# A change to a kernel

A Trainium2 kernel in raw Bass. Each change is traced through the code before it is run; then its result is given, and at the end why.

## The inputs

From the reference program:

~~~python
kernel_name = 'mk_conv_attn_hybrid_d2_conv_nchw384_r4_2e5aeb'
~~~

The reference program's inputs, by name, type and shape:

~~~text
x: float32 [32, 96, 32, 32]
L0_conv_qkv_w: float32 [96, 288]
L0_conv_proj_w: float32 [96, 96]
L0_conv_proj_b: float32 [96]
L0_conv_ln_g: float32 [96]
L0_conv_ln_b: float32 [96]
L0_conv_fc1_w: float32 [96, 384]
L0_conv_fc1_b: float32 [384]
L0_conv_fc2_w: float32 [384, 96]
L0_conv_fc2_b: float32 [96]
L1_attn_Wk: float32 [96, 96]
L1_attn_Wq: float32 [96, 96]
L1_attn_Wv: float32 [96, 96]
L1_attn_Wp: float32 [96, 96]
L1_attn_bp: float32 [96]
L1_ffn_W1: float32 [384, 96]
L1_ffn_b1: float32 [384]
L1_ffn_W2: float32 [96, 384]
L1_ffn_b2: float32 [96]
~~~

## The kernel

This version passes the check below. Parts that the changes do not touch are left out, as marked.

~~~python
import concourse.bass as bass
from concourse import mybir
from contextlib import ExitStack
import math
FP32 = mybir.dt.float32
BF16 = mybir.dt.bfloat16
U32 = mybir.dt.uint32
ALU = mybir.AluOpType
ACT = mybir.ActivationFunctionType
AX = mybir.AxisListType
BATCH, C, SIDE = 32, 96, 32
L = SIDE * SIDE
P = 128
TILES = L // P
BANK = 512
# ... lines 16 to 19 left out
HEADS, HD = 6, C // 6
# ... lines 21 to 24 left out
STACK = 6 * HD
# ... lines 26 to 28 left out
NEG = -1.0e30
# ... lines 30 to 34 left out
def _above(sem_wait, sem, value):
    if not isinstance(value, int) or value > 0:
        sem_wait(sem, value)
def _constants(nc, ctx):
    def sb(name, shape, dt=FP32):
        return ctx.enter_context(nc.sbuf_tensor(name, shape, dt))
    w = {}
    w["ident"] = sb("ident", [P, P])
    w["ident_bf"] = sb("ident_bf", [P, P], BF16)
    w["mask_queries"] = sb("mask_queries", [P, P], BF16)
# ... lines 45 to 62 left out
def prepare(nc, w, A):
    ctx = ExitStack()
    with ctx:
        def sb(name, shape, dt=FP32):
            return ctx.enter_context(nc.sbuf_tensor(name, shape, dt))
        def sem(name):
            return ctx.enter_context(nc.semaphore(name))
# ... lines 70 to 95 left out
        bank = [ctx.enter_context(nc.psum_tensor(f"prep{i}", [P, BANK], FP32)) for i in range(8)]
# ... lines 97 to 121 left out
        with nc.Block() as block:
# ... lines 123 to 129 left out
            def _(pool):
# ... lines 131 to 134 left out
                link(pool.affine_select(out=w["ident"][:, :], in_=w["ident"][:, :], compare_op=ALU.not_equal,
                                        fill=1.0, base=0, pattern=[[-1, P]], channel_multiplier=1), 2)
                link(pool.memset(w["ident_bf"][:, :], 0.0), 3)
                link(pool.affine_select(out=w["ident_bf"][:, :], in_=w["ident_bf"][:, :], compare_op=ALU.not_equal,
                                        fill=1.0, base=0, pattern=[[-1, P]], channel_multiplier=1), 4)
                link(pool.memset(w["mask_queries"][:, :], 0.0), 5)
                link(pool.affine_select(out=w["mask_queries"][:, :], in_=w["mask_queries"][:, :],
                                        compare_op=ALU.is_ge, fill=NEG, base=0, pattern=[[-1, P]],
                                        channel_multiplier=1), 6)
                n = 6
                for name, size, value in (("group_mean", GN_CH, 1.0 / GN_CH),
# ... lines 146 to 148 left out
                    link(pool.affine_select(out=v, in_=v, compare_op=ALU.is_ge, fill=0.0, base=0,
                                            pattern=[[-size, C // size], [0, size]], channel_multiplier=1), n + 2)
                    link(pool.affine_select(out=v, in_=v, compare_op=ALU.is_ge, fill=0.0, base=size - 1,
                                            pattern=[[size, C // size], [0, size]], channel_multiplier=-1), n + 3)
                    n += 3
                link(pool.memset(w["centre"][:, :], -1.0 / C), n + 1)
                link(pool.affine_select(out=w["centre"][:, :], in_=w["centre"][:, :], compare_op=ALU.not_equal,
                                        fill=1.0 - 1.0 / C, base=0, pattern=[[-1, C]], channel_multiplier=1), n + 2)
                assert n + 2 == MADE
            @block.vector
            def _(dve):
# ... lines 160 to 170 left out
                link(dve.tensor_scalar(g_fc1[:, :], fc1_raw[:, :], lng[:, 0:1], None, ALU.mult))
# ... lines 172 to 185 left out
                link(dve.tensor_reduce(s1[:, :], w1_t[:, 0:GROUPS * gs1].rearrange("p (g n) -> p g n", n=gs1),
                                       AX.X, ALU.add))
                link(dve.tensor_reduce(s2[:, :, :], w2_t[:, :, 0:GROUPS * gs2].rearrange("p k (g n) -> p k g n", n=gs2),
                                       AX.X, ALU.add))
                link(dve.tensor_reduce(sp2[:, :], s2[:, :, :].rearrange("p k g -> p g k"), AX.X, ALU.add))
# ... lines 191 to 205 left out
            def _(pe):
# ... lines 207 to 218 left out
                for k in range(CHUNKS):
                    mm = pe.transpose(bank[7][:, k * C:(k + 1) * C], w2_raw[:, k * P:(k + 1) * P], idn[0:C, 0:C])
                mm.then_inc(products, 1)
# ... lines 222 to 227 left out
def _pipeline(eng, body, items, stages, unroll, ahead=0):
    first = -(-(stages + 2) // unroll) * unroll
    count = (items - ahead - first) // unroll
    last = first + count * unroll
    def peeled(i):
        body(i, i % unroll, i // unroll, lambda s: 0 <= i - s < items)
    for i in range(-ahead, first):
        peeled(i)
    with eng.Fori(0, count) as k:
        for r in range(unroll):
            body(k * unroll + (first + r), r, k + first // unroll, lambda s: True)
    for i in range(last, items + stages - 1):
        peeled(i)
def _dmas(lap, slot, back, slots):
    return (lap + ((slot - back) // slots + 1)) * 16
def conv_block(nc, w, x_in, x1, rows):
    with ExitStack() as ctx:
        def sb(name, shape, dt=FP32):
            return ctx.enter_context(nc.sbuf_tensor("cb_" + name, shape, dt))
        def sem(name):
            return ctx.enter_context(nc.semaphore("cb_" + name))
        X = sb("x", [C, 2, L])
        XR = sb("x_again", [C, 2, L])
        X1 = sb("x1", [C, 2, L])
        XS = sb("xs", [C, 2, L])
# ... lines 253 to 256 left out
        QKV = sb("qkv", [P, 2, TILES, 4 * C])
# ... lines 258 to 264 left out
        KH = sb("k_hat", [P, 2, TILES, C])
        XN = sb("xn", [P, 2, TILES, C])
# ... lines 267 to 272 left out
        OH = sb("o_hat", [P, TILES, C])
        AM = sb("attn_matrix", [C, C])
        MM = sb("query_matrix", [C, C])
        XNT = sb("xn_t", [C, L])
        OHT = sb("o_hat_t", [C, L])
# ... lines 278 to 286 left out
        def part(slot, n):
            return PK[:, slot, :, :].bitcast(BF16).rearrange("p r (m d) -> p r m d", d=HD)[:, :, n:n + 6:5, :]
        pq, pt, pf, po = (ctx.enter_context(nc.psum_tensor("cb_ps_" + n, [P, 2 * BANK], FP32))
                          for n in ("qkv", "turn", "hidden", "out"))
        KV, M_, G_ = po[0:C, 0:C], po[0:C, C:2 * C], po[0:C, 2 * C:2 * C + 3]
# ... lines 292 to 300 left out
        S = {n: sem(n) for n in names}
        def halves(ps):
            return ps[:, :].rearrange("p (a n) -> p a n", a=2)[:, :, 0:4 * C]
        with nc.Block() as block:
            @block.sync
            def _(sp):
                def body(i, r, lap, on):
                    if on(-1):
                        _above(sp.wait_ge, S["xs_ready"], i)
                        sp.dma_start(X[:, (r + 1) % 2, :], x_in[i + 1]).then_inc(x_loaded[(r + 1) % 2], 16)
                    if on(3):
                        _above(sp.wait_ge, S["x1_ready"], i - 4)
# ... lines 313 to 326 left out
            def _(dve):
                def body(i, r, lap, on):
                    q = (r + 1) % 2
                    if on(5):
                        dve.wait_ge(S["a_copied"], TILES * (i - 4))
                        dve.tensor_reduce(AVS[:, :], ASQ[:, :, :], AX.X, ALU.add).then_inc(S["a_sums"], 1)
                    if on(2):
                        dve.wait_ge(S["kv_done"], i - 1)
                        dve.tensor_tensor(AM[:, :], KV, w["head_blocks"][:, :], ALU.mult).then_inc(S["a_ready"], 1)
                    if on(3):
                        dve.wait_ge(S["o_squares"], i - 2)
                        dve.tensor_reduce(OS[:, :], OSQ[:, :, :].rearrange("p t (h d) -> p (t h) d", d=LIN_DIM),
                                          AX.X, ALU.add).then_inc(S["o_sums"], 1)
                        dve.wait_ge(S["o_roots"], i - 2)
                        _above(dve.wait_ge, S["ohat_ready"], i - 3)
                        dve.reciprocal(OI[:, :], OR[:, :]).then_inc(S["o_scale"], 1)
                    if on(0):
                        _above(dve.wait_ge, S["xs_ready"], i)
# ... lines 345 to 347 left out
                        dve.scalar_tensor_tensor(out=GV[:, 0:1], in0=GS[:, 0:1], scalar=GS[:, 0:1], in1=GS[:, 2:3],
                                                 op0=ALU.mult, op1=ALU.subtract).then_inc(S["gn_var"], 1)
# ... lines 350 to 352 left out
                    if on(5):
                        dve.wait_ge(S["a_roots"], i - 4)
                        _above(dve.wait_ge, S["v_ready"], i - 6)
                        dve.reciprocal(ASC[:, q, :], AVR[:, :]).then_inc(S["a_scale"], 1)
                        dve.wait_ge(S["a_scale"], i - 4)
                        _above(dve.wait_ge, S["mid_ready"], i - 5)
                        dve.tensor_tensor(AQK[:, :, :, :].rearrange("p (t j) s d -> p t (j s d)", j=HEADS),
                                          AQKV[:, q, :, 0:2 * C], _bcast(ASC[:, q, :], 2, 2 * C),
                                          ALU.mult).then_inc(S["qk_ready"], 1)
# ... lines 362 to 365 left out
                    if on(1):
                        dve.wait_ge(S["squares"], 2 * i)
                        dve.tensor_reduce(VS[:, :], SQ[:, :, 2 * C:3 * C], AX.X, ALU.add)
                        dve.tensor_reduce(NS[:, :, :],
                                          SQ[:, :, 0:2 * C].rearrange("p t (h d) -> p t h d", d=LIN_DIM),
                                          AX.X, ALU.add).then_inc(S["norm_sums"], 1)
# ... lines 372 to 375 left out
                        dve.tensor_tensor(XN[:, q, :, :], QKV[:, q, :, 3 * C:4 * C], _bcast(XRS[:, :], 2, C),
                                          ALU.mult).then_inc(S["xn_ready"], 1)
                        dve.tensor_tensor(KH[:, q, :, :].rearrange("p t (h d) -> p t h d", d=LIN_DIM),
                                          QKV[:, q, :, C:2 * C].rearrange("p t (h d) -> p t h d", d=LIN_DIM),
                                          _bcast(KR[:, :, :], 3, LIN_DIM), ALU.mult).then_inc(S["khat_ready"], 1)
                    if on(-1):
                        dve.wait_ge(x_loaded[q], _dmas(lap, r, -1, 2))
                        for a in range(2):
                            dve.bn_stats(STATS[:, a, :], X[:, q, a * BANK:(a + 1) * BANK]).then_inc(S["bn_parts"], 1)
                        dve.wait_ge(S["bn_parts"], 2 * i + 4)
                        _above(dve.wait_ge, S["g_done"], i + 1)
                    if on(3):
                        dve.wait_ge(S["out_done"], i - 2)
                        dve.wait_ge(xr_loaded[q], _dmas(lap, r, 3, 2))
                        _above(dve.wait_ge, x1_stored[q], _dmas(lap, r, 5, 2))
                        _above(dve.wait_ge, S["a_psum"], TILES * (i - 4))
                        dve.scalar_tensor_tensor(out=X1[:, q, :], in0=po[0:C, :], scalar=w["out_bias"][:, 0:1],
                                                 in1=XR[:, q, :], op0=ALU.add, op1=ALU.add).then_inc(S["x1_ready"], 1)
                    if on(-1):
                        dve.bn_aggr(MV[:, 0:2], STATS[:, :, :]).then_inc(S["bn_done"], 1)
                        dve.wait_ge(S["bn_done"], i + 2)
                        dve.scalar_tensor_tensor(out=MV[:, 2:3], in0=MV[:, 0:1], scalar=MV[:, 0:1], in1=MV[:, 1:2],
                                                 op0=ALU.mult, op1=ALU.add).then_inc(S["mv_ready"], 1)
                    if on(2):
                        dve.wait_ge(S["u_done"], i - 1)
                        dve.wait_ge(S["qv_ready"], i - 1)
                        _above(dve.wait_ge, S["ohat_ready"], i - 2)
                        dve.scalar_tensor_tensor(out=O[:, :, :].rearrange("p (a t) c -> p a (t c)", a=2),
                                                 in0=QV[:, r, :, :].rearrange("p (a t) c -> p a (t c)", a=2),
                                                 scalar=0.5, in1=halves(pf), op0=ALU.mult,
                                                 op1=ALU.add).then_inc(S["o_ready"], 1)
                    if on(0):
# ... lines 408 to 410 left out
                        _above(dve.wait_ge, S["u_done"], i - 1)
                        dve.tensor_scalar(XS[:, r, :], X[:, r, :], GS[:, 0:1], GV[:, 2:3], ALU.subtract,
                                          ALU.mult).then_inc(S["xs_ready"], 1)
                _pipeline(dve, body, BATCH, 7, 2, ahead=1)
            @block.gpsimd
            def _(pool):
                def body(i, r, lap, on):
                    q = (r + 1) % 2
                    if on(3):
                        pool.wait_ge(S["o_scale"], i - 2)
                        _above(pool.wait_ge, S["oht_psum"], i - 3)
                        pool.tensor_tensor(OH[:, :, :].rearrange("p t (h d) -> p (t h) d", d=LIN_DIM),
                                           O[:, :, :].rearrange("p t (h d) -> p (t h) d", d=LIN_DIM),
                                           _bcast(OI[:, :], 2, LIN_DIM), ALU.mult).then_inc(S["ohat_ready"], 1)
                    if on(5):
                        pool.wait_ge(S["a_scale"], i - 4)
                        _above(pool.wait_ge, rows_stored[q], _dmas(lap, r, 7, 2))
                        v = PK[:, q, :, PW:PW + HD].bitcast(FP32).rearrange("p (t j) d -> p t j d", j=HEADS)
                        pool.tensor_tensor(v, AQKV[:, q, :, 2 * C:3 * C].rearrange("p t (j d) -> p t j d", d=HD),
                                           _bcast(_bcast(ASC[:, q, :], 2, HEADS), 3, HD),
                                           ALU.mult).then_inc(S["v_ready"], 1)
                        pool.wait_ge(S["high_ready"], i - 4)
                        _above(pool.wait_ge, S["low_ready"], i - 5)
                        pool.tensor_tensor(AR1[:, :, :, :], AQK[:, :, :, :], part(q, 0),
                                           ALU.subtract).then_inc(S["rest_ready"], 1)
                    if on(1):
                        pool.wait_ge(S["norm_roots"], 2 * i)
                        pool.tensor_tensor(QV[:, q, :, :].rearrange("p t (h d) -> p t h d", d=LIN_DIM),
                                           QKV[:, q, :, 2 * C:3 * C].rearrange("p t (h d) -> p t h d", d=LIN_DIM),
                                           _bcast(NR[:, q, :, 0:8], 3, LIN_DIM), ALU.mult).then_inc(S["qv_ready"], 1)
# ... lines 441 to 445 left out
            def _(act):
                def body(i, r, lap, on):
# ... lines 448 to 461 left out
                    if on(1):
                        for t in range(TILES):
                            act.wait_ge(S["qkv_psum"], 8 * (i - 1) + t + 1)
                            act.activation(QKV[:, q, t, :], pq[:, (t % 2) * BANK:(t % 2) * BANK + 4 * C],
# ... lines 466 to 473 left out
                    if on(5):
                        act.wait_ge(S["qk_ready"], i - 4)
                        _above(act.wait_ge, rows_stored[q], _dmas(lap, r, 7, 2))
# ... lines 477 to 486 left out
                    if on(2):
                        for k in range(CHUNKS):
                            for a in range(2):
                                act.wait_ge(S["fc1_psum"], 6 * (i - 2) + 2 * k + a + 1)
                                act.activation(HT[:, r, k, a * BANK:(a + 1) * BANK], pf[:, a * BANK:(a + 1) * BANK],
                                               ACT.Silu, bias=w["fc1_bias"][:, k:k + 1]).then_inc(S["hid_ready"], 1)
                    if on(4):
                        for t in range(TILES):
                            act.wait_ge(S["a_psum"], TILES * (i - 4) + t + 1)
                            if t == 0:
                                _above(act.wait_ge, S["v_ready"], i - 5)
                                _above(act.wait_ge, S["a_sums"], i - 4)
                            act.activation(AQKV[:, r, t, :], pq[:, (t % 2) * BANK:(t % 2) * BANK + 3 * C], ACT.Copy)
                            act.activation(ASQ[:, t, :], pq[:, (t % 2) * BANK + 3 * C:(t % 2) * BANK + 4 * C],
# ... lines 501 to 503 left out
            def _(pe):
                def hidden(i, k):
                    for a in range(2):
                        if k:
                            pe.wait_ge(S["hid_ready"], 6 * (i - 2) + 2 * k + a - 1)
                        pe.matmul(pf[:, a * BANK:(a + 1) * BANK], w["fc1"][:, k * P:(k + 1) * P],
                                  XNT[:, a * BANK:(a + 1) * BANK], start=True, stop=True).then_inc(S["fc1_psum"], 1)
                def body(i, r, lap, on):
                    q = (r + 1) % 2
                    if on(2):
                        pe.wait_ge(S["xn_ready"], i - 1)
                        _above(pe.wait_ge, S["oht_ready"], i - 3)
                        for t in range(TILES):
                            mm = pe.transpose(pt[0:C, t * P:(t + 1) * P], XN[:, r, t, :], w["ident"][:, :])
                        mm.then_inc(S["xnt_psum"], 1)
# ... lines 519 to 521 left out
                    if on(2):
                        for t in range(TILES):
                            mm = pe.matmul(KV, KH[:, r, t, :], QKV[:, r, t, 2 * C:3 * C], start=(t == 0),
                                           stop=(t == TILES - 1))
                        mm.then_inc(S["kv_done"], 1)
# ... lines 527 to 530 left out
                    if on(1):
                        pe.wait_ge(S["xs_ready"], i)
                        for t in range(TILES):
# ... lines 534 to 539 left out
                            pe.matmul(pq[:, (t % 2) * BANK:(t % 2) * BANK + 4 * C], XS[:, q, t * P:(t + 1) * P],
# ... lines 541 to 545 left out
                    if on(3):
# ... lines 547 to 549 left out
                        for t in range(TILES):
                            mm = pe.transpose(pt[0:C, t * P:(t + 1) * P], OH[:, t, :], w["ident"][:, :])
                        mm.then_inc(S["oht_psum"], 1)
                    if on(2):
                        pe.wait_ge(S["xnt_ready"], i - 1)
                        _above(pe.wait_ge, S["o_ready"], i - 2)
                        hidden(i, 0)
                    if on(3):
                        if on(2):
                            pe.wait_ge(S["m_ready"], i - 1)
                        for a in range(2):
                            half = slice(a * BANK, (a + 1) * BANK)
                            for k in range(CHUNKS):
                                pe.matmul(po[0:C, half], w["fc2"][:, k, :], HT[:, q, k, half], start=(k == 0),
                                          stop=False)
                            if a == 0:
                                pe.wait_ge(S["oht_ready"], i - 2)
                            mm = pe.matmul(po[0:C, half], w["proj"][:, :], OHT[:, half], start=False, stop=True)
                        mm.then_inc(S["out_done"], 1)
                    if on(2):
                        hidden(i, 1)
                        hidden(i, 2)
                    if on(4):
                        for t in range(TILES):
                            if t >= 2:
                                pe.wait_ge(S["a_copied"], 8 * (i - 4) + t - 1)
                            elif on(1):
                                pe.wait_ge(S["qkv_copied"], 8 * (i - 1) + t + 7)
                            elif on(5):
                                pe.wait_ge(S["a_copied"], 8 * (i - 5) + t + 7)
                            pe.matmul(pq[:, (t % 2) * BANK:(t % 2) * BANK + 4 * C], X1[:, r, t * P:(t + 1) * P],
                                      w["w_attn"][:, :], start=True, stop=True).then_inc(S["a_psum"], 1)
                    if on(2):
                        pe.wait_ge(S["m_ready"], i - 1)
                        pe.wait_ge(S["hid_ready"], 6 * (i - 1))
                        for t in range(TILES):
                            c0 = (t // 4) * BANK + (t % 4) * C
                            mm = pe.matmul(pf[:, c0:c0 + C], XS[:, r, t * P:(t + 1) * P], MM[:, :], start=True,
                                           stop=True)
                        mm.then_inc(S["u_done"], 1)
                _pipeline(pe, body, BATCH, 7, 2)
def _score_units():
    half = TILES // 2
    units = [[(kb, kb, 1) for kb in range(half)], [(kb, kb, 1) for kb in range(half, TILES)]]
    units += [[(kb, half, half)] for kb in range(half)]
    units += [[(kb, kb + 1, half - 1 - kb), (TILES - 2 - kb, TILES - 1 - kb, kb + 1)] for kb in range(half - 1)]
    return units
def _quarter(qb):
    half = TILES // 2
    return qb if qb < half else TILES - 1 - qb
def causal_attention(nc, w, rows, att):
    scale = C ** -0.5
    UNITS = _score_units()
# ... lines 603 to 622 stand in the diff
            return ctx.enter_context(nc.sbuf_tensor("at_" + name, shape, dt))
        def pb(name, shape, dt=FP32):
            return ctx.enter_context(nc.psum_tensor("at_ps_" + name, shape, dt))
        def sem(name):
            return ctx.enter_context(nc.semaphore("at_" + name))
        ST = sb("stacks", [P, SLOTS, TILES, PACK], U32)
        SPREAD = sb("spread", [P, SLOTS, 2, TILES, P], BF16)
        TURNED = sb("turned", [P, SLOTS, 2, TILES, P], BF16)
# ... lines 631 to 647 stand in the diff
        max_ps = bank[:, 2 * P:2 * P + P // 2].bitcast(BF16)
        out_ps = bank[:, 0:2 * P].rearrange("p (t d) -> p t d", d=VW)
        loaded = [sem(f"loaded{i}") for i in range(SLOTS)]
# ... lines 651 to 657 stand in the diff
        dst = att.rearrange("b l (j d) -> (b l j) d", d=HD).rearrange("(h t p) d -> h p t d", t=TILES, p=P)
        with nc.Block() as block:
            @block.sync
            def _(sp):
                def body(i, r, lap, on):
                    if on(0):
                        _above(sp.wait_ge, S["spread"], i)
                        sp.dma_start(ST[:, r, :, :], src[i]).then_inc(loaded[r], 16)
                    if on(1):
                        q = (r - 1) % SLOTS
                        if not on(0):
                            sp.wait_ge(S["spread"], i)
                        sp.dma_start_transpose(TURNED[:, q, :, :, :].rearrange("p m t n -> p (m t) n"),
                                               SPREAD[:, q, :, :, :].rearrange("p m t n -> p (m t n)")
                                               ).then_inc(turned_in[q], 16)
                    if on(6):
                        q = (r - 6) % SLOTS
                        sp.wait_ge(S["out_ready"], i - 5)
                        sp.dma_start(dst[i - 6][:, 0:HALF, :], AT[:, q, 0:HALF, :]).then_inc(stored[q], 16)
                        sp.dma_start(dst[i - 6][:, HALF:TILES, :], AT[:, q, TILES - 1:HALF - 1:-1, :]
                                     ).then_inc(stored[q], 16)
                _pipeline(sp, body, NHEADS, 7, SLOTS)
                for r in range(SLOTS):
                    sp.wait_ge(stored[r], 2 * 16 * (NHEADS // SLOTS))
            @block.gpsimd
            def _(pool):
                pool.memset(V[:, :, :, HD:VW], 0.0).then_inc(S["zeros_set"], 1)
                pool.wait_ge(S["zeros_set"], 1)
                pool.memset(V[:, :, :, HD:HD + 1], 1.0)
                pool.memset(SPREAD[:, :, :, :, STACK:P], 0.0).then_inc(S["ends_set"], 1)
                pool.wait_ge(S["ends_set"], 1)
                pool.memset(SPREAD[:, :, 0, :, STACK:STACK + 2], 1.0)
# ... lines 690 to 703 stand in the diff
                        _above(pool.wait_ge, turned_in[r], _dmas(lap, r, SLOTS, SLOTS))
                        v = ST[:, r, :, PW:PW + HD].bitcast(FP32)
                        pool.tensor_tensor(V[:, r, :, 0:HD], v, ONE[:, :, :].broadcast_to([P, TILES, HD]), ALU.mult)
                        k, q = ST[:, r, :, 0:PW], ST[:, r, :, PW + HD:PACK]
                        ks, qs = (SPREAD[:, r, m, :, 0:STACK].bitcast(U32) for m in range(2))
                        h = HD // 2
                        pool.tensor_copy(ks[:, :, 0:3 * h], k)
                        pool.tensor_copy(ks[:, :, 3 * h:5 * h], k[:, :, 0:2 * h])
                        pool.tensor_copy(ks[:, :, 5 * h:6 * h], k[:, :, 0:h])
                        pool.tensor_copy(qs[:, :, 0:3 * h].rearrange("p t (m d) -> p t m d", m=3),
                                         q[:, :, 0:h].rearrange("p t (m d) -> p t m d", m=1)
                                         .broadcast_to([P, TILES, 3, h]))
                        pool.tensor_copy(qs[:, :, 3 * h:5 * h].rearrange("p t (m d) -> p t m d", m=2),
# ... lines 717 to 722 stand in the diff
                def turn_max(h, slot):
                    pe.wait_ge(S["max_parts"], h + 1)
                    _above(pe.wait_ge, S["out_ready"], h - 2)
                    pe.transpose(max_ps[:, :], MP[:, slot % 2, :], w["ident_bf"][:, :]
                                 ).then_inc(S["max_turned"], 1)
                def turn_out(h, turned):
                    pe.wait_ge(S["out_copied"], h + 1)
                    _above(pe.wait_ge, S["out_ready"], h)
                    if turned:
                        pe.wait_ge(S["max_copied"], h + 3)
                    for a in range(2):
                        mm = pe.transpose(bank[:, a * P:(a + 1) * P], OT[:, a * P:(a + 1) * P], w["ident"][:, :])
# ... lines 735 to 751 stand in the diff
                    _above(pe.wait_ge, S["probs"], NU * h + u - KBANKS + 1)
                    bank_k, c0 = (slot * NU + u) % KBANKS, 0
                    for kb, q0, n in UNITS[u]:
                        mm = pe.matmul(pk[:, bank_k, c0:c0 + n * P], KT[:, slot, kb * P:(kb + 1) * P],
                                       QT[:, slot, q0 * P:(q0 + n) * P], start=(c0 == 0), stop=True,
                                       skip_group_check=True)
                        c0 += n * P
                    mm.then_inc(S["k_scores"], 1)
                def values(h, slot, v):
                    u = (v + DIAG) % NU
                    if u < DIAG:
                        pe.wait_ge(S["masked"], h + 1)
                    else:
# ... lines 765 to 771 stand in the diff
                            row, col = VW * _quarter(qb), P * (qb // HALF)
                            mm = pe.matmul(pv[row:row + VW, col:col + P], V[:, slot, kb, :],
                                           probs[:, c0:c0 + P],
                                           start=(v == 0), stop=True, skip_group_check=True)
                            c0 += P
# ... lines 777 to 797 stand in the diff
                def body(i, r, lap, on):
                    for u in range(NU):
                        back, k = 3 - (u - LAG) // NU, (u - LAG) % NU
                        if on(back):
                            h, slot = i - back, (r - back) % SLOTS
                            act.wait_ge(S["k_scores"], NU * h + k + 1)
                            if k < DIAG:
                                if k == 0:
# ... lines 806 to 813 stand in the diff
                            act.wait_ge(S["max_turned"], i - 2)
# ... lines 815 to 821 stand in the diff
                        if u == OUT_COPY and on(5):
                            act.wait_ge(S["values"], NU * (i - 4))
                            act.activation(OT[:, :], pv[:, :], ACT.Copy).then_inc(S["out_copied"], 1)
# ... lines 825 to 839 stand in the diff
                            dve.wait_ge(S["recip"], i - 4)
# ... lines 841 to 852 stand in the diff
    LIMIT = QB - QEPS
    REST = BATCH - GROUPS * GB
    with ExitStack() as ctx:
        def sb(name, shape, dt=FP32):
            return ctx.enter_context(nc.sbuf_tensor("ff_" + name, shape, dt))
        def sem(name):
            return ctx.enter_context(nc.semaphore("ff_" + name))
        AR = sb("att_rows", [P, 2, TILES, C])
        X1 = sb("x1", [C, 2, L])
        AT = sb("att_t", [C, L])
        X2 = sb("x2", [C, GB, L])
        SQ = sb("squares", [P, TILES, C])
        VS = sb("var_sums", [P, TILES])
        VR = sb("var_roots", [P, TILES])
        SCALE = sb("scale", [P, TILES])
        XN = sb("xn", [P, 2, TILES, C])
        XNT = sb("xn_t", [C + 1, L])
        Y1 = sb("hidden", [P, GB, CHUNKS, L])
        Y2 = sb("ffn", [C, GB, L])
        OUT = sb("out", [C, 2, L])
        G1, G2 = sb("max1", [P, GB * CHUNKS]), sb("max2", [C, GB])
        ROW = sb("row_of_ones", [1, P])
        M1, M2 = sb("group_max1", [P, 4]), sb("group_max2", [C, 4])
        pt, py, pc, pf = (ctx.enter_context(nc.psum_tensor("ff_ps_" + n, [P, 2 * BANK], FP32))
                          for n in ("turn", "out", "centred", "hidden"))
        xc = pc[:, :].rearrange("p (a n) -> p a n", a=2)[:, :, 0:4 * C]
        a_loaded = [sem(f"att_loaded{i}") for i in range(2)]
        x_loaded = [sem(f"x1_loaded{i}") for i in range(2)]
        stored = [sem(f"stored{i}") for i in range(2)]
        names = ("ones_set att_turned att_copied y_done x2_ready xc_done squares var_sums var_roots scale xn_ready "
                 "xn_turned xnt_ready y1_psum y1_copied y1_max max1 all_max1 scale1 gelu h_ready y2_psum y2_ready "
                 "y2_max max2 all_max2 scale2 limited out_ready").split()
        S = {n: sem(n) for n in names}
        def groups(eng, body):
            body(0, lambda j: j, GB)
            with eng.Fori(1, GROUPS) as g:
                body(g, lambda j: g * GB + j, GB)
            body(GROUPS, lambda j: GROUPS * GB + j, REST)
        def first(g):
            return isinstance(g, int) and g == 0
        with nc.Block() as block:
            @block.sync
            def _(sp):
                def load(j, entry):
                    sp.dma_start(AR[:, j % 2, :, :], att[entry].rearrange("(t p) c -> p t c", p=P)
                                 ).then_inc(a_loaded[j % 2], 16)
                    sp.dma_start(X1[:, j % 2, :], x1[entry]).then_inc(x_loaded[j % 2], 16)
                def body(g, n, size):
                    for j in range(GB):
                        if not first(g):
                            sp.wait_ge(S["out_ready"], n(j + 1) - GB)
                            sp.dma_start(y_out[n(j) - GB], OUT[:, j % 2, :]).then_inc(stored[j % 2], 16)
# ... lines 905 to 918 left out
            def _(pe):
                pe.wait_ge(S["ones_set"], 2)
                def body(g, n, size):
                    full = size == GB
                    def hidden(j, k):
                        for a in range(2):
                            if k or j:
                                pe.wait_ge(S["y1_copied"], 6 * n(j) + 2 * k + a - 1)
                            pe.matmul(pf[:, a * BANK:(a + 1) * BANK], w["w1"][:, k * P:(k + 1) * P],
                                      XNT[:, a * BANK:(a + 1) * BANK], start=True, stop=True
# ... lines 929 to 934 left out
                    def spread_max(M, name, all_name, g):
                        parts = M.shape[0]
                        pe.wait_ge(S[name], 2 * g + 2)
                        pe.matmul(pc[0:parts, BANK:BANK + 1], ROW[:, 0:parts], M[0:1, 1:2], start=True, stop=True
                                  ).then_inc(S[all_name], 1)
                    for j in range(size + 2):
                        if full and j >= 2:
                            pe.wait_ge(S["xn_ready"], n(j - 1))
                            for t in range(TILES):
                                mm = pe.transpose(pt[0:C, t * P:(t + 1) * P], XN[:, j % 2, t, :], w["ident"][:, :])
                            mm.then_inc(S["xn_turned"], 1)
                        if full and 1 <= j <= size:
                            pe.wait_ge(S["x2_ready"], n(j))
                            for t in range(TILES):
                                c0 = (t // 4) * BANK + (t % 4) * C
                                mm = pe.matmul(pc[:, c0:c0 + C], X2[:, j - 1, t * P:(t + 1) * P], w["centre"][:, :],
                                               start=True, stop=True)
                            mm.then_inc(S["xc_done"], 1)
                        if j < size:
# ... lines 954 to 956 left out
                            for t in range(TILES):
                                mm = pe.transpose(pt[0:C, t * P:(t + 1) * P], AR[:, j % 2, t, :], w["ident"][:, :])
                            mm.then_inc(S["att_turned"], 1)
                        if j == 0 and not first(g):
# ... lines 961 to 964 left out
                        if j < size:
# ... lines 966 to 968 left out
                            elif not first(g):
                                pe.wait_ge(S["y2_ready"], n(0) - 1)
                            for a in range(2):
                                half = slice(a * BANK, (a + 1) * BANK)
                                mm = pe.matmul(py[0:C, half], w["wp"][:, :], AT[:, half], start=True, stop=True)
                            mm.then_inc(S["y_done"], 1)
                        if j == 0 and not first(g):
# ... lines 976 to 983 left out
                    for j in range(size):
# ... lines 985 to 987 left out
                        for k in range(CHUNKS):
                            pe.wait_ge(S["h_ready"], 3 * n(j) + k + 1)
                            for a in range(2):
                                half = slice(a * BANK, (a + 1) * BANK)
                                mm = pe.matmul(banks[0:C, half], w["w2"][:, k, :], Y1[:, j, k, half], start=(k == 0),
                                               stop=(k == CHUNKS - 1))
                        mm.then_inc(S["y2_psum"], 1)
                groups(pe, body)
            @block.scalar
            def _(act):
                def body(g, n, size):
                    full = size == GB
                    for j in range(size + 2):
# ... lines 1001 to 1013 left out
                        if full and j >= 2:
                            for k in range(CHUNKS):
                                for a in range(2):
                                    act.wait_ge(S["y1_psum"], 6 * n(j - 2) + 2 * k + a + 1)
                                    act.activation(Y1[:, j - 2, k, a * BANK:(a + 1) * BANK],
                                                   pf[:, a * BANK:(a + 1) * BANK], ACT.Copy
# ... lines 1020 to 1033 left out
            def _(dve):
                dve.memset(ROW[:, :], 1.0).then_inc(S["ones_set"], 1)
                dve.memset(XNT[C:C + 1, :], 1.0).then_inc(S["ones_set"], 1)
                def group_scale(g, entry, peak, maxima, M, name, all_name, scale_name):
                    dve.wait_ge(S[peak], entry)
                    dve.tensor_reduce(M[:, 0:1], maxima[:, :], AX.X, ALU.max).then_inc(S[name], 1)
                    dve.wait_ge(S[all_name], 2 * g + 1)
                    dve.tensor_reduce(M[0:1, 1:2], pc[0:1, 0:M.shape[0]], AX.X, ALU.max).then_inc(S[name], 1)
                    dve.wait_ge(S[all_name], 2 * g + 2)
                    dve.tensor_scalar(M[:, 2:3], pc[0:M.shape[0], BANK:BANK + 1], QEPS, 1.0 / QB, ALU.add, ALU.mult
# ... lines 1044 to 1046 left out
                def body(g, n, size):
                    full = size == GB
                    def peak1(j):
                        for k in range(CHUNKS):
                            dve.wait_ge(S["y1_copied"], 6 * n(j) + 2 * k + 2)
                            dve.tensor_reduce(G1[:, CHUNKS * j + k:CHUNKS * j + k + 1], Y1[:, j, k, :], AX.X,
                                              ALU.max, apply_absolute_value=True).then_inc(S["y1_max"], 1)
                    def output(j):
                        dve.tensor_scalar(Y2[:, j, :], Y2[:, j, :], M2[:, 3:4], LIMIT, ALU.mult, ALU.min
# ... lines 1056 to 1062 left out
                    if not first(g):
                        group_scale(g - 1, n(0), "y2_max", G2, M2, "max2", "all_max2", "scale2")
                        dve.wait_ge(S["scale2"], 2 * g)
                    for j in range(max(size + 2, GB)):
                        if not first(g) and j < GB:
                            output(j)
                        if full and 1 <= j <= size:
                            q = (j - 1) % 2
                            dve.wait_ge(S["squares"], n(j))
                            dve.tensor_reduce(VS[:, :], SQ[:, :, :], AX.X, ALU.add).then_inc(S["var_sums"], 1)
# ... lines 1073 to 1075 left out
                            for a in range(2):
                                ins = dve.tensor_tensor(XN[:, q, 4 * a:4 * a + 4, :],
                                                        xc[:, a, :].rearrange("p (t c) -> p t c", c=C),
                                                        _bcast(SCALE[:, 4 * a:4 * a + 4], 2, C), ALU.mult)
                            ins.then_inc(S["xn_ready"], 1)
                        if j < size:
                            dve.wait_ge(S["y_done"], n(j + 1))
                            if not first(g):
# ... lines 1084 to 1092 left out
                    if not first(g):
# ... lines 1094 to 1096 left out
                    for j in range(size + 1):
# ... lines 1098 to 1102 left out
                        if j:
                            dve.wait_ge(S["y2_ready"], n(j))
                            dve.tensor_reduce(G2[:, j - 1:j], Y2[:, j - 1, :], AX.X, ALU.max,
# ... lines 1106 to 1138 left out
~~~

## The check

Each version is built for the chip and then run in the instruction-level simulator with its race detector on. The run must end, and the outputs must be finite and agree with the reference within bounds. A version can fail by a data race, a semaphore race, a deadlock, NaN or inf, wrong values, a read of memory that it has not written, or a refusal by the build. The simulator fills memory that was never written with NaN and refuses most reads of bytes that still belong to an earlier tile.

## Change 1, to the kernel above

~~~diff
--- before.py
+++ after.py
@@ -603,20 +603,18 @@
     NU = len(UNITS)
     DIAG = 2
     HALF = TILES // 2
-    RING = NU - DIAG
+    WIDE = NU - DIAG
     SLOTS = 6
-    BATCH_UNITS = 3
-    KBANKS = 2
-    QBANKS = 4
-    QROWS = [(7, 0), (6, 2), (5, 0), (4, 2), (3, 0), (2, 1), (1, 2), (0, 3)]
-    QFREE = [-2, 0, 1, 2, 3, 3, 4, 4]
-    NQ = len(QROWS)
-    QSTEP = [0, 1, 2, 3, 5, 6, 7, 8]
-    LAG = 8
-    VALUES_LAG = LAG + 4
-    MAX_TURN, MAX_COPY, MAX_SEND = 3, 3, 4
-    OUT_COPY, OUT_TURN = 3, 6
-    OUT_QROW = 6
+    BATCHES = {4: (0, 1, 2, 3, 4), 8: (5, 6, 7, 8)}
+    QBANKS, KBANKS = 4, 2
+    QUNITS = [(qb, k0, min(BANK, (qb + 1) * P - k0)) for qb in range(TILES)
+              for k0 in range(0, (qb + 1) * P, BANK)]
+    NQ = len(QUNITS)
+    QSTEP = [0, 1, 2, 2, 3, 4, 5, 6, 6, 6, 7, 8]
+    LAG = 11
+    VALUES_LAG = 14
+    MAX_TURN, MAX_COPY, OUT_COPY, OUT_TURN = 2, 3, 3, 8
+    OUT_QUNIT = 11
     VW = 32
     with ExitStack() as ctx:
         def sb(name, shape, dt=FP32):
@@ -631,17 +629,18 @@
         V = sb("v", [P, SLOTS, TILES, VW])
         KT = TURNED[:, :, 0, :, :].rearrange("p s t n -> p s (t n)")
         QT = TURNED[:, :, 1, :, :].rearrange("p s t n -> p s (t n)")
-        NM = sb("neg_max", [P, 2, TILES])
+        MX = sb("unit_max", [P, 2, TILES, 2])
+        NM = sb("neg_max", [P, TILES])
         MP = sb("max_parts", [P, 2, P], BF16)
         MT = sb("max_rows", [2 * TILES, 2, P], BF16)
-        PR = sb("probs", [P, RING, BANK])
+        PR = sb("probs", [P, 2, WIDE, BANK])
         DP = sb("diag_probs", [P, 2, DIAG, BANK])
         TICK = sb("tick", [P, 2])
         RC = sb("recip", [P, TILES])
         ONE = sb("one", [P, 1, 1])
         OT = sb("out_t", [P, 2 * P])
         AT = sb("att", [P, SLOTS, TILES, HD])
-        pq = pb("queries", [P, QBANKS * BANK])
+        pq = pb("queries", [P, QBANKS, BANK])
         pk = pb("keys", [P, KBANKS, BANK])
         pv = pb("values", [P, 2 * P])
         bank = pb("turn", [P, BANK])
@@ -651,7 +650,7 @@
         stored = [sem(f"stored{i}") for i in range(SLOTS)]
         turned_in = [sem(f"turned_in{i}") for i in range(SLOTS)]
         max_in = [sem(f"max_in{i}") for i in range(SLOTS)]
-        names = ("zeros_set one_set ends_set parts_set masked spread q_scores row_max max_high max_parts max_turned "
+        names = ("zeros_set one_set ends_set parts_set max_set masked spread q_scores unit_max head_max max_high max_parts max_turned "
                  "max_copied k_scores probs values out_copied out_turned recip out_ready").split()
         S = {n: sem(n) for n in names}
         src = rows.rearrange("b l (j n) -> (b l j) n", n=PACK).rearrange("(h t p) n -> h p t n", t=TILES, p=P)
@@ -690,14 +689,6 @@
                 pool.memset(ONE[:, :, :], 1.0).then_inc(S["one_set"], 1)
                 pool.wait_ge(S["one_set"], 1)
                 def body(i, r, lap, on):
-                    if on(4):
-                        slot = (r - 4) % SLOTS
-                        pool.wait_ge(S["probs"], NU * (i - 4) + DIAG)
-                        pool.tensor_tensor(TICK[:, slot % 2:slot % 2 + 1], ONE[:, :, 0], ONE[:, :, 0], ALU.mult)
-                        blocks = DP[:, slot % 2, :, :].rearrange("p u (t n) -> p (u t) n", n=P)
-                        pool.affine_select(out=blocks, in_=blocks, compare_op=ALU.is_ge, fill=0.0, base=0,
-                                           pattern=[[0, TILES], [1, P]], channel_multiplier=-1
-                                           ).then_inc(S["masked"], 1)
                     if on(0):
                         pool.wait_ge(loaded[r], _dmas(lap, r, 0, SLOTS))
                         _above(pool.wait_ge, S["values"], NU * (i - SLOTS + 1))
@@ -717,6 +708,14 @@
                                          q[:, :, h:2 * h].rearrange("p t (m d) -> p t m d", m=1)
                                          .broadcast_to([P, TILES, 2, h]))
                         pool.tensor_copy(qs[:, :, 5 * h:6 * h], q[:, :, 2 * h:3 * h]).then_inc(S["spread"], 1)
+                    if on(4):
+                        slot = (r - 4) % SLOTS
+                        pool.wait_ge(S["probs"], NU * (i - 4) + DIAG)
+                        pool.tensor_tensor(TICK[:, slot % 2:slot % 2 + 1], ONE[:, :, 0], ONE[:, :, 0], ALU.mult)
+                        blocks = DP[:, slot % 2, :, :].rearrange("p u (t n) -> p (u t) n", n=P)
+                        pool.affine_select(out=blocks, in_=blocks, compare_op=ALU.is_ge, fill=0.0, base=0,
+                                           pattern=[[0, TILES], [1, P]], channel_multiplier=-1
+                                           ).then_inc(S["masked"], 1)
                 _pipeline(pool, body, NHEADS, 7, SLOTS)
             @block.tensor
             def _(pe):
@@ -735,17 +734,16 @@
                     mm.then_inc(S["out_turned"], 1)
                 def query_scores(h, r, lap, u):
                     slot = (r - 2) % SLOTS
-                    qb, b0 = QROWS[u]
+                    qb, k0, n = QUNITS[u]
                     if u == 0:
                         pe.wait_ge(turned_in[slot], _dmas(lap, r, 2, SLOTS))
-                    _above(pe.wait_ge, S["row_max"], NQ * h + QFREE[u])
-                    n = (qb + 1) * P
-                    for k0 in range(0, n, BANK):
-                        m = min(BANK, n - k0)
-                        pe.matmul(pq[:, b0 * BANK + k0:b0 * BANK + k0 + m], QT[0:STACK, slot, qb * P:n],
-                                  KT[0:STACK, slot, k0:k0 + m], start=True, stop=True)
-                    pe.matmul(pq[:, b0 * BANK + n - P:b0 * BANK + n], w["ident_bf"][:, :], w["mask_queries"][:, :],
-                              start=False, stop=True, skip_group_check=True).then_inc(S["q_scores"], 1)
+                    _above(pe.wait_ge, S["unit_max"], NQ * h + u - QBANKS + 1)
+                    mm = pe.matmul(pq[:, u % QBANKS, 0:n], QT[0:STACK, slot, qb * P:(qb + 1) * P],
+                                   KT[0:STACK, slot, k0:k0 + n], start=True, stop=True)
+                    if k0 + n == (qb + 1) * P:
+                        mm = pe.matmul(pq[:, u % QBANKS, n - P:n], w["ident_bf"][:, :], w["mask_queries"][:, :],
+                                       start=False, stop=True, skip_group_check=True)
+                    mm.then_inc(S["q_scores"], 1)
                 def key_scores(h, slot, lands, u):
                     if u == 0:
                         pe.wait_ge(max_in[slot], lands)
@@ -765,7 +763,7 @@
                         pe.wait_ge(S["probs"], NU * h + u + 1)
                     if v == 0:
                         _above(pe.wait_ge, S["out_copied"], h)
-                    probs = DP[:, slot % 2, u, :] if u < DIAG else PR[:, u - DIAG, :]
+                    probs = DP[:, slot % 2, u, :] if u < DIAG else PR[:, slot % 2, u - DIAG, :]
                     c0 = 0
                     for kb, q0, n in UNITS[u]:
                         for qb in range(q0, q0 + n):
@@ -777,21 +775,21 @@
                     mm.then_inc(S["values"], 1)
                 def body(i, r, lap, on):
                     for u in range(NU):
-                        if u == MAX_TURN and on(3):
-                            turn_max(i - 3, (r - 3) % SLOTS)
                         if on(2):
                             for nq in range(NQ):
                                 if QSTEP[nq] == u:
                                     query_scores(i - 2, r, lap, nq)
+                        if u == MAX_TURN and on(3):
+                            turn_max(i - 3, (r - 3) % SLOTS)
+                        back, v = 3 - (u - VALUES_LAG) // NU, (u - VALUES_LAG) % NU
+                        if on(back) and v in BATCHES:
+                            for x in BATCHES[v]:
+                                values(i - back, (r - back) % SLOTS, x)
+                        if u == OUT_TURN and on(5):
+                            turn_out(i - 5, on(3))
                         back, k = 3 - (u - LAG) // NU, (u - LAG) % NU
                         if on(back):
                             key_scores(i - back, (r - back) % SLOTS, _dmas(lap, r, back, SLOTS), k)
-                        back, v = 3 - (u - VALUES_LAG) // NU, (u - VALUES_LAG) % NU
-                        if on(back) and v % BATCH_UNITS == BATCH_UNITS - 1:
-                            for x in range(v - BATCH_UNITS + 1, v + 1):
-                                values(i - back, (r - back) % SLOTS, x)
-                        if u == OUT_TURN and on(5):
-                            turn_out(i - 5, on(3))
                 _pipeline(pe, body, NHEADS, 7, SLOTS)
             @block.scalar
             def _(act):
@@ -806,8 +804,8 @@
                                     _above(act.wait_ge, S["values"], NU * (h - 1))
                                 probs = DP[:, slot % 2, k, :]
                             else:
-                                _above(act.wait_ge, S["values"], NU * (h - 1) + k - DIAG + 1)
-                                probs = PR[:, k - DIAG, :]
+                                _above(act.wait_ge, S["values"], NU * (h - 2) + k - DIAG + 1)
+                                probs = PR[:, slot % 2, k - DIAG, :]
                             act.activation(probs, pk[:, (slot * NU + k) % KBANKS, :], ACT.Exp,
                                            scale=scale).then_inc(S["probs"], 1)
                         if u == MAX_COPY and on(3):
@@ -815,7 +813,6 @@
                             _above(act.wait_ge, max_in[(r - 5) % SLOTS], _dmas(lap, r, 5, SLOTS))
                             act.activation(MT[:, (r - 3) % 2, :], max_ps[0:2 * TILES, :], ACT.Copy
                                            ).then_inc(S["max_copied"], 1)
-                        if u == MAX_SEND and on(3):
                             q = (r - 3) % SLOTS
                             act.wait_ge(S["max_copied"], i - 2)
                             act.dma_start(QT[STACK:STACK + 2, q, :], MT[:, q % 2, :]).then_inc(max_in[q], 16)
@@ -825,15 +822,13 @@
                 _pipeline(act, body, NHEADS, 7, SLOTS)
             @block.vector
             def _(dve):
+                dve.memset(MX[:, :, :, :], -3.0e38).then_inc(S["max_set"], 1)
                 dve.memset(MP[:, :, :], 0.0).then_inc(S["parts_set"], 1)
+                dve.wait_ge(S["max_set"], 1)
                 dve.wait_ge(S["parts_set"], 1)
                 def body(i, r, lap, on):
-                    for u, (qb, b0) in enumerate(QROWS):
-                        if on(2):
-                            dve.wait_ge(S["q_scores"], NQ * (i - 2) + u + 1)
-                            dve.tensor_reduce(NM[:, r % 2, qb:qb + 1], pq[:, b0 * BANK:b0 * BANK + (qb + 1) * P], AX.X,
-                                              ALU.max, negate=True).then_inc(S["row_max"], 1)
-                        if u == OUT_QROW and on(5):
+                    for u, (qb, k0, n) in enumerate(QUNITS):
+                        if u == OUT_QUNIT and on(5):
                             q = (r - 5) % SLOTS
                             dve.wait_ge(S["out_turned"], i - 4)
                             dve.reciprocal(RC[:, :], out_ps[:, :, HD]).then_inc(S["recip"], 1)
@@ -841,12 +836,20 @@
                             _above(dve.wait_ge, stored[q], 2 * _dmas(lap, r, 5 + SLOTS, SLOTS))
                             dve.tensor_tensor(AT[:, q, :, :], out_ps[:, :, 0:HD], _bcast(RC[:, :], 2, HD),
                                               ALU.mult).then_inc(S["out_ready"], 1)
+                        if on(2):
+                            dve.wait_ge(S["q_scores"], NQ * (i - 2) + u + 1)
+                            dve.tensor_reduce(MX[:, r % 2, qb, k0 // BANK:k0 // BANK + 1], pq[:, u % QBANKS, 0:n], AX.X,
+                                              ALU.max).then_inc(S["unit_max"], 1)
                     if on(2):
-                        dve.wait_ge(S["row_max"], NQ * (i - 1))
+                        dve.wait_ge(S["unit_max"], NQ * (i - 1))
+                        _above(dve.wait_ge, S["max_parts"], i - 2)
+                        dve.tensor_reduce(NM[:, :], MX[:, r % 2, :, :], AX.X, ALU.max,
+                                          negate=True).then_inc(S["head_max"], 1)
+                        dve.wait_ge(S["head_max"], i - 1)
                         _above(dve.wait_ge, S["max_turned"], i - 3)
-                        dve.tensor_copy(MP[:, r % 2, 0:TILES], NM[:, r % 2, :]).then_inc(S["max_high"], 1)
+                        dve.tensor_copy(MP[:, r % 2, 0:TILES], NM[:, :]).then_inc(S["max_high"], 1)
                         dve.wait_ge(S["max_high"], i - 1)
-                        dve.tensor_tensor(MP[:, r % 2, TILES:2 * TILES], NM[:, r % 2, :], MP[:, r % 2, 0:TILES],
+                        dve.tensor_tensor(MP[:, r % 2, TILES:2 * TILES], NM[:, :], MP[:, r % 2, 0:TILES],
                                           ALU.subtract).then_inc(S["max_parts"], 1)
                 _pipeline(dve, body, NHEADS, 7, SLOTS)
 def project_and_ffn(nc, w, att, x1, y_out):
~~~

### Trace

1. The diff, hunk by hunk.
 - Constants: RING becomes WIDE; BATCHES replaces BATCH_UNITS; QUNITS replaces QROWS and QFREE; QSTEP, LAG 11, VALUES_LAG 14, and the MAX and OUT steps are new.
 - Buffers: MX [P,2,8,2] added; NM loses its parity dim; PR gains one, [P,2,WIDE,BANK]; pq becomes [P,4,512].
 - Semaphores: `row_max` leaves; `max_set`, `unit_max`, `head_max` arrive.
 - Pool: the mask block moves behind the spread block.
 - PE: query_scores goes by unit; values reads PR by parity; the order inside a step changes.
 - ACT: PR wait and index; the max send joins the copy.
 - DVE: MX memset, unit reduces, the out block moved, the final NM reduce.

2. Constants by hand. TILES is 8, so `_score_units` gives 2+4+3 units: NU=9, DIAG=2, WIDE=7. QUNITS has one unit for each of qb 0..3 and two for each of 4..7, so NQ=12. QSTEP has 12 ascending entries, 0 to 8. BATCHES covers v 0..8 once. BATCH=32 with 6 heads each suggests 192 heads, a multiple of SLOTS=6; SLOTS is even, so head parity equals slot parity.

3. Space. pq keeps four 2 KiB banks, so PSUM is unchanged. PR grows from 14336 to 28672 bytes a partition, MX adds 128, NM shrinks. With PACK=64 (24+16+24 from the copies), ST 12288, SPREAD and TURNED 24576 each, V 6144, PR 28672, DP 8192 and the small ones come to about 110 KB. The Trainium skill's SBUF page gives about 208 KiB usable, and the weights left out would need to be very large to matter.

4. Operands. A query matmul has stationary QT[0:96, 128 columns], moving KT of n≤512, and output `pq[:, u % QBANKS, 0:n]` inside one bank. The mask goes only to the unit with `k0 + n == (qb + 1) * P`: for qb=5, units (0,512) and (512,256), mask on columns 128:256 of the second. `start=True` just before it set the written bits on those columns, so the `start=False` mask adds. The DVE reduce has one PSUM input and a [P,1] fp32 SBUF output. All legal.

5. Does a pq bank get overwritten early? Unit u of head h waits `unit_max` at 12h+u-3, meaning unit 12h+u-4 has been reduced, which is the last user of bank u%4 as 12 is a multiple of 4. Head 0 unit 3 waits for 0 and skips; unit 4 waits for 1. Closed, and with it bank collisions on pq: a DVE read and a PE write meet in one bank only across that wait.

6. Is MX fully written before `NM` is reduced? For qb<4 the second column is never reduced into; the memset of -3.0e38 fills it, and `dve.wait_ge(S["max_set"], 1)` orders it. It is finite in fp32 and loses every max. The wait on `unit_max` 12(i-1) covers heads up to i-2, the current one. The single NM is protected by `max_parts` ≥ i-2 (head i-3's last reader), then `head_max` ≥ i-1 orders the copy. Rewriting MX two steps later follows that same head_max wait. MP keeps `max_turned` ≥ i-3, covering head i-4 of equal parity.

7. PE schedule at step i. Values: u-14 is -14 at u=0, so back 5, v=4: values(i-5, 0..4). At u=4 back 5, v=8: values(i-5, 5..8). Other u give v not in BATCHES. Keys: u=0,1 give k=7,8 of head i-5; u=2..8 give k=0..6 of head i-4. ACT uses the same LAG, so its order matches the pk alternation (54 units per six slots, even).

8. Can values at u=0 wait for something later? It needs probs of units 2..6 of head i-5, done by ACT in step i-1, and `out_copied` i-5, ACT step i-1 at u=3. At u=4, v=5 and 6 need units 7 and 8: their key scores are at PE u=0,1 and exps at ACT u=0,1. v=7,8 need `masked` i-4, which pool body i-1 supplies.

9. Does the moved mask close a cycle? Pool body i-1 now first does spread(i-1), which waits `values` 9(i-6), heads up to i-7, finished at PE step i-2, and loaded(i-1) from sp body i-1. The sp body i-2 before it waits `out_ready` i-7, from DVE step i-3. `turned_in` there is head i-7's. Everything is earlier, so masked arrives. In the other direction, query_scores(i-2) needs the transpose in sp body i-1, hence spread in pool body i-2, behind mask(i-7), which needs ACT step i-3. No cycle.

10. ACT at u=3 runs exp k=1, the max copy and send, then the out copy waiting `values` 9(i-4). PE reaches those values at u=4. Before them key score k=1 needs probs through unit 8 of head i-5 (ACT u=1), and query unit 5 needs two units reduced. The later k=2 needs exp 0 and k=3 needs exp 1, both ahead of the out copy. Key k=4 at u=6 needs exp 2 at ACT u=4, behind the out copy, which PE u=4 has released. Closed.

11. Does DVE lock with PE at OUT_QUNIT=11? DVE waits `out_turned` i-4 before reducing unit 11. PE issues query unit 11 at u=8 needing only units 0..7 reduced, then turn_out, which needs ACT's u=3 copies and `out_ready` i-5 from DVE step i-1. All can finish without unit 11. turn_max(i-3) at u=2 needs `max_parts` i-2 from the end of DVE step i-1, whose queries PE has already issued.

12. Shared `bank`: turn_max waits `out_ready` h-2 = i-5, after DVE read head i-6. turn_out waits `max_copied` i-2, after ACT read head i-3. PE, ACT and DVE accesses alternate by waits. OT is rewritten after values that PE issued behind the previous turn_out; the Trainium skill's TensorE page says matmuls complete in program order, so those transposes have finished.

13. PR reuse. `_above(act.wait_ge, S["values"], NU * (h - 2) + k - DIAG + 1)`: unit k is value v=k-2, so head h-2's use of the same parity slot is complete; h=0,1 skip. PE reads `PR[:, slot % 2, u - DIAG, :]` with the same parity. DP still waits `values` 9(h-1), which follows masked for head h-2.

14. Max send: `max_copied` i-2 still stands before the DMA. MT reuse keeps the `max_in` wait for head i-5. Query reads touch rows 0:96 while the DMA writes 96:98, and keys wait on max_in. TURNED reuse for head i-7 is covered by spread(i-1), which waited for values through head i-7, which lie behind all its key scores.

15. Ends. If NHEADS is 192, the loop covers 12..191 and the peeled tail runs to 197. Step 195 has k=0..6 of head 191, step 196 the rest, its values and turn_out(191, False), step 197 the store. Every removed name (`row_max`, RING, BATCH_UNITS, QROWS, QFREE, MAX_SEND, OUT_QROW) has no remaining use in the function.

16. Weighing: no fault remains. The riskiest new access is ACT's early write of PR for the next head while PE still reads the previous one; the parity index with the `NU * (h - 2) + k - DIAG + 1` wait closes it. The later out copy and moved mask only wait on earlier work. The forecast is that it passes.

Verdict before the run: it passes the check (chance of passing: 92 in 100).

### Result

The version failed with a data race.

~~~text
PsumBankConflict: PSUM bank conflict (core 0): PE WRITE(at_ps_turn) and the earlier Activation READ(at_ps_turn) both use PSUM bank 7, partitions 0-31, and nothing orders them: the earlier instruction is Activation instruction #1313 and engine PE is only synchronized with Activation instructions through #1312.
Prior Instruction I-6688 : ACT Activation wait:S[at_max_turned]>=1 out=[dt.bfloat16@at_max_rows_set:[[256, 16], [1, 128]]] in=[dt.bfloat16@at_ps_turn_set+512:[[1024, 16], [1, 128]], 0, 1, 0] func=ActivationFunctionType.Copy  update:S[at_max_copied]++1
Current Instruction I-4387 :  PE Matmult wait:S[at_max_parts]>=2 out=[dt.bfloat16@at_ps_turn_set+512:[[1024, 128], [1, 128]]] in=[dt.bfloat16@ident_bf_set:[[128, 128], [1, 128]], dt.bfloat16@at_max_parts_set+128:[[256, 128], [1, 128]]] start_tensor_calc=True stop_tensor_calc=True is_transpose=True tile_size=(128, 128) tile_position=(0, 0)  update:S[at_max_turned]++1
~~~

## Trying a fix

The message pairs two accesses to bank 7. ACT's I-6688, waiting `max_turned` >= 1, copies head 0's `max_ps`; PE's I-4387, waiting `max_parts` >= 2, is `turn_max(1)`. PE knows Activation only through #1312; the copy is #1313. `turn_max` waits for `max_parts` and, from head 3, `out_ready`, never for `max_copied`. With LAG 8, head 0's key scores at step 4 waited for `probs` ahead of `turn_max` at u=3, and those exps follow the copy. LAG 11 moves its first key score to u=2 of step 4, behind `turn_max` there. From step 5 the k=8 wait at u=1 covers the copy by accident. Step 12's alternation claim misses this start. `turn_max` itself must wait for the previous head's copy; restoring LAG would undo the schedule.

~~~diff
--- before.py
+++ after.py
@@ -722,4 +722,5 @@
                 def turn_max(h, slot):
                     pe.wait_ge(S["max_parts"], h + 1)
+                    _above(pe.wait_ge, S["max_copied"], h)
                     _above(pe.wait_ge, S["out_ready"], h - 2)
                     pe.transpose(max_ps[:, :], MP[:, slot % 2, :], w["ident_bf"][:, :]
~~~

Waiting for `max_copied` >= h puts head h-1's ACT read before head h's transpose; head 0 skips it. That copy sits at u=3 of ACT's preceding step and needs only that step's `turn_max`, earlier key scores and an older max DMA, so no cycle appears. The next increment depends on this transpose, so the count cannot race. No space is added. The remaining risk is another startup ordering that the old schedule supplied by accident; none shows in the printed lines. Chance of passing: 88 in 100.

The patched version passed the check.

The run confirms that the added `max_copied` wait closes the reported race and that no other fault fails the check; the patched version was not run on a chip. It cures the fault. The try's list of what the copy needs is one item short: the exponentials ahead of it on ACT also wait for `values`. PE issues those values in steps before the one that holds the new wait, so there is still no cycle. Head 1's transpose is held until head 0's copy is done; for later heads the wait restates an order that the key scores and values already bring, at one wait per head. No other printed place needs mending.

## Why change 1 failed

The rule that decides the case is in the Trainium skill's PSUM page: a TensorE write and a ScalarE read in one bank and quadrant need an order. Before the change, key unit 0 of head 0 ran at step 3, u=8, and waited `max_in`, which counts a DMA that ACT sends after `max_copied`. A chip could raise the collision or read overwritten rows; whether the timing meets was not run.

The trace in hindsight. Step 12 went wrong: "PE, ACT and DVE accesses alternate by waits." It checked only the steady state, with `out_ready` i-5 and `max_copied` i-2, and did not run the first heads. At i=4, h=1, `_above` drops the wait on h-2=-1, and `turn_out` has not yet run, since it needs `on(5)`. Step 7 had already placed key unit 0 of head i-4 at u=2, and the printed body puts `turn_max` ahead of `key_scores` in that u. Comparing this with the old LAG of 8 would have shown the lost `max_in` wait. Step 16's "no fault remains" falls with it.

To carry over. When a lag or the issue order in a software pipeline changes, run the first heads with every skipped `_above` wait, and ask which other wait, such as a later consumer's DMA wait, had ordered the reuse of a shared buffer or PSUM bank there.
